# A change to a kernel

A Trainium2 kernel in raw Bass. Each change is traced through the code before it is run; then its result is given, and at the end why.

## The inputs

From the reference program:

~~~python
kernel_name = 'mk_adaln_d1_jaxref_r4_8d4f0b'
~~~

The reference program's inputs, by name, type and shape:

~~~text
L0_attn_x: float32 [8, 512, 256]
L0_attn_Wq: float32 [256, 256]
L0_attn_bq: float32 [256]
L0_attn_Wk: float32 [256, 256]
L0_attn_bk: float32 [256]
L0_attn_Wv: float32 [256, 256]
L0_attn_bv: float32 [256]
L0_attn_Wo: float32 [256, 256]
L0_attn_bo: float32 [256]
L0_ffn_weight: float32 [256, 256]
L0_ffn_bias: float32 [256]
L0_c: float32 [8, 256]
L0_wmod: float32 [256, 1536]
~~~

## The kernel

This version passes the check below. Parts that the changes do not touch are left out, as marked.

~~~python
from contextlib import ExitStack
import concourse.bass as bass
from concourse import mybir
ALU = mybir.AluOpType
ACT = mybir.ActivationFunctionType
F32 = mybir.dt.float32
F32R = mybir.dt.float32r
F8 = mybir.dt.float8e4
I32 = mybir.dt.int32
AX_X = mybir.AxisListType.X
P = 128
HEADS = 16
LN_EPS = 1e-5
BLOCK = 32
FP6_MAX = 7.5
MX_EPS = 1e-30
TO_E4M3 = 64.0
TIE_DOWN = -(2.0 ** -21) / TO_E4M3
def adaln_block(nc, x, wq, bq, wk, bk, wv, bv, wo, bo, wf, bf, cond, wmod, out):
    B, L, D = x.shape
    NT = L // P
    NC = D // P
    DH = D // HEADS
    HC = HEADS // NC
    INV_SCALE = 1.0 / float(DH) ** 0.5
    NB = D // BLOCK
    MODS = wmod.shape[1] // D
    assert P % DH == 0 and L == 512 and D == 256
    OFFS = [0]
    while 2 * max(OFFS[-1], 1) < L or OFFS[-1] == 0:
        OFFS.append(max(1, 2 * OFFS[-1]))
    NO = len(OFFS)
    assert NO == 10
    SLOT = [2 * (n % 4) + n // 4 for n in range(8)] + [8, 10]
    NS = 11
    REST = NS
    SLOTS = NS + 1
    SCOL = 192
    CHUNKS = SLOTS // 4
    QK_POOL = [3, 6, 7, 9]
    QK_DVE = [n for n in range(NO) if n not in QK_POOL]
    V_EARLY = 4
    V_AT, HT_AT, XDT_AT, FFN_AT, SUM_AT, QKP_AT = [0, 0, 1, 2], 1, 6, [8, 8, 9, 9], [2, 3, 4], [5, 5, 10]
    QK_AT = {0: [4], 1: [5], 2: [8]}
    QUANT_AT, DEQUANT_AT, RESULT_AT = 3, 4, 9
    PV_POOL = [0, 2, 4, 6, 8]
    PV_DVE = [n for n in range(NO) if n not in PV_POOL]
    ORDER = [0, 1, REST] + list(range(2, NO))
    SETS = [[0, 1, 2, 3], [4, 5, 6, 7], [8, 9]]
    GABO, GA, GB, GBBF, CB, SB = range(6)
    NROWS, NATT = 6, 2
    rows_dram = nc.dram_tensor("mod_rows", [B, NROWS, D], F32, kind="Internal")
    cols_dram = nc.dram_tensor("mod_cols", [B, P, 2 * NC], F32, kind="Internal")
    with ExitStack() as ctx:
        def sb(name, shape, dt=F32):
            return ctx.enter_context(nc.sbuf_tensor(name, shape, dt))
        def sem(name):
            return ctx.enter_context(nc.semaphore(name))
        ps01, ps23, ps45, ps67 = (ctx.enter_context(nc.psum_tensor(f"ps{i}", [P, 2, 512], F32)) for i in range(4))
        ident = sb("ident", [P, P])
# ... lines 61 to 87 left out
        rows_att = sb("rows_att", [P, NATT, D])
        rows_ffn = sb("rows_ffn", [P, NROWS - NATT, D])
        cols = sb("cols", [P, 2 * NC])
        x_in = sb("x_in", [P, NT, D])
        x_norm = sb("x_norm", [P, NT, D])
# ... lines 93 to 97 left out
            .rearrange("p (s c) q -> p s c q", c=NC)
        vT = sb("vT", [P, NC, L])
        v_sum_next = sb("v_sum_next", [P, NC])
        v_sum = sb("v_sum", [P, NC])
        sum1, negmean1, sq1, var1, rstd1, shift1 = (sb(nm, [P, NT]) for nm in
                                                    ("sum1", "negmean1", "sq1", "var1", "rstd1", "shift1"))
        stats2 = sb("stats2", [P, NT, 6])
        mean2, diff2, var2, negmean2, rstd2, shift2 = (sb(nm, [P, NT]) for nm in
                                                       ("mean2", "diff2", "var2", "negmean2", "rstd2", "shift2"))
        prod = sb("prod", [P, NO, NC, L])
        s_sb = sb("s_sb", [P, L])
        s2_sb = sb("s2_sb", [64, L])
        mx = sb("mx", [P, NT, HEADS])
        mx0 = sb("mx0", [P, NT, HEADS])
        em = sb("em", [P, NT, HEADS])
# ... lines 113 to 123 left out
        x_res_b = sb("x_res_b", [P, NT, D])
        x1 = sb("x1", [P, NT, D])
        x1_b = sb("x1_b", [P, NT, D])
        x1_norm = sb("x1_norm", [P, NT, D])
# ... lines 128 to 140 left out
        s_spill = sem("modulation_spilled")
# ... lines 142 to 147 left out
        s_xin = sem("x_in_loaded")
        s_cols = sem("cols_loaded")
        s_rowsa = sem("attention_rows_loaded")
        s_rowsf = sem("ffn_rows_loaded")
        s_xres = sem("x_res_loaded")
        s_out = sem("out_stored")
        s_ln1 = sem("layer_norm1_act_step")
        s_var1 = sem("layer_norm1_variance_ready")
        s_rs1 = sem("layer_norm1_pool_step")
        s_ln2 = sem("layer_norm2_dve_step")
        s_var2 = sem("layer_norm2_variance_ready")
        s_rs2 = sem("layer_norm2_pool_step")
        s_xnorm = sem("x_norm_ready")
        s_hTp = sem("hT_in_psum")
        s_hT = sem("hT_ready")
        s_qkp = sem("qk_in_psum")
# ... lines 164 to 184 left out
        s_pv = sem("pv_product_done")
        s_pvadd = sem("pv_dve_step")
        s_pvpool = sem("pv_pool_added")
        s_o = sem("attention_out_ready")
        s_wog = sem("wo_gated")
        s_wfg = sem("wf_gated")
        s_xrb = sem("x_res_biased")
        s_yp = sem("y_in_psum")
        s_x1 = sem("x1_ready")
        s_x1b = sem("x1_biased")
        s_post = sem("post_dve_step")
        s_x1n = sem("x1_norm_ready")
        s_mod = sem("x1_norm_scaled")
        s_h2 = sem("h2_ready")
# ... lines 199 to 203 left out
        s_ffp = sem("ffn_in_psum")
        s_outb = sem("out_ready")
        CONST_SUM = 5 + 4 * NC
        CONST_BC = CONST_SUM + 3
        CONST_ALL = CONST_BC + NO - 1
        SETUP_COLS, SETUP_MOD, SETUP_WF, SETUP_ROWS = 6, 7, 13, 20
        NLN1, NRS1, NLN2, NRS2 = 3, 2, 3, 2
        NPOST = 3
        NSM = 5
        TILE = [(t // 2, (t % 2) * D) for t in range(NT)]
        QK_N, QP_N, PV_N = len(QK_DVE), len(QK_POOL), NO
        PP_N, PD_N = len(PV_POOL), len(PV_DVE)
        def by_token(ps):
            return ps[:, :, :].rearrange("p k (t c) -> p (k t) c", c=D)
        def over(small, n):
            return small.unsqueeze(2).broadcast_to([small.shape[0], small.shape[1], n])
        def iterations(eng, step):
            step(-2, True, False, False, False)
            step(-1, True, True, False, False)
            step(0, True, True, True, False)
            step(1, True, True, True, True)
            with eng.Fori(2, B - 2) as b:
                step(b, True, True, True, True)
            step(B - 2, False, True, True, True)
            step(B - 1, False, False, True, True)
            step(B, False, False, False, True)
        def first(b):
            return isinstance(b, int) and b == 0
        def b_is(b, value):
            return isinstance(b, int) and b == value
        block = ctx.enter_context(nc.Block())
        @block.sync
        def _(sp):
# ... lines 237 to 241 left out
            sp.dma_start(wmod_sb[:, :, 0:n_cols], wmod_v[:, :, 0:n_cols]).then_inc(s_wmod[0], 16)
            sp.dma_start(x_in[:, :, :], x[0].rearrange("(t p) c -> p t c", p=P)).then_inc(s_xin, 16)
            def weight(i):
                v = (wq, wk, wv, wo, wf)[i]
                sp.dma_start(w_raw[:, i, :, :], v.rearrange("(c p) k -> p c k", p=P)).then_inc(s_w_in[i], 16)
# ... lines 247 to 254 left out
            def loads(b):
                sp.wait_ge(s_xnorm, b)
                sp.dma_start(x_in[:, :, :], x[b].rearrange("(t p) c -> p t c", p=P)).then_inc(s_xin, 16)
            def col_loads(b):
                sp.wait_ge(s_hT, b)
                sp.dma_start(cols[:, :], cols_dram.ap()[b]).then_inc(s_cols, 16)
# ... lines 261 to 302 left out
        def _(pool):
            nc.gpsimd.memset(ident[:, :], 0.0).then_inc(s_const, 1)
            pool.wait_ge(s_const, 1)
            nc.gpsimd.affine_select(out=ident[:, :], in_=ident[:, :], compare_op=ALU.not_equal, fill=1.0, base=0,
                                    pattern=[[-1, P]], channel_multiplier=1).then_inc(s_const, 1)
            nc.gpsimd.memset(tie[:, :], TIE_DOWN).then_inc(s_const, 1)
            nc.gpsimd.memset(minus_half[:, :], -0.5).then_inc(s_const, 1)
            nc.gpsimd.memset(sel_sum[:, :, :, :], 1.0).then_inc(s_const, 1)
            pool.wait_ge(s_const, 5)
            n = 5
            for half_ in range(2):
                for c in range(NC):
# ... lines 315 to 318 left out
                    n += 1
                    pool.wait_ge(s_const, n)
                    nc.gpsimd.affine_select(out=v, in_=v, compare_op=ALU.is_ge, fill=0.0, base=DH - 1 - DH * base,
                                            pattern=[[DH, 32]], channel_multiplier=-1).then_inc(s_const, 1)
# ... lines 323 to 325 left out
            for part in range(2):
                pool.wait_ge(s_const, CONST_SUM + 1 + part)
                v = sel_bc_f[:, :, :, :].rearrange("p s c (g k) -> p s (c g) k", k=DH)
                nc.gpsimd.affine_select(out=v, in_=v, compare_op=ALU.not_equal, fill=1.0, base=-16 * part,
                                        pattern=[[-32, 4], [-1, HEADS], [0, DH]],
                                        channel_multiplier=1).then_inc(s_const, 1)
            for n in range(1, NO):
                nc.gpsimd.memset(prod[:, n, :, 0:OFFS[n]], 0.0).then_inc(s_const, 1)
            def gate_projection(b):
                pool.wait_ge(s_rowsa, 16 * b + 16)
                if first(b):
                    pool.wait_ge(s_wTe, 4)
                else:
                    pool.wait_ge(s_yp, b)
                nc.gpsimd.tensor_tensor(wo_g[:, :, :], wT[:, 3, :, :],
                                        rows_att[:, GA:GA + 1, :].broadcast_to([P, NC, D]), ALU.mult).then_inc(s_wog, 1)
            def bias_x(b):
                pool.wait_ge(s_xres, 16 * b + 16)
                if not first(b):
                    pool.wait_ge(s_x1, b)
                nc.gpsimd.tensor_tensor(x_res_b[:, :, :], x_res[:, :, :],
                                        rows_att[:, GABO:GABO + 1, :].broadcast_to([P, NT, D]),
                                        ALU.add).then_inc(s_xrb, 1)
            def ffn_row(i):
                return rows_ffn[:, i - NATT:i - NATT + 1, :]
            def gate_ffn(b):
                if first(b):
                    pool.wait_ge(s_wTe, 5)
                else:
                    pool.wait_ge(s_ffp, b)
                nc.gpsimd.tensor_tensor(wf_g[:, :, :], wT[:, 4, :, :],
                                        ffn_row(GB).broadcast_to([P, NC, D]), ALU.mult).then_inc(s_wfg, 1)
            def rstd_before(b):
                pool.wait_ge(s_var1, b + 1)
                nc.gpsimd.tensor_tensor(rstd1[:, :], var1[:, :], minus_half[:, :], ALU.pow).then_inc(s_rs1, 1)
                pool.wait_ge(s_rs1, NRS1 * b + 1)
                nc.gpsimd.tensor_tensor(shift1[:, :], negmean1[:, :], rstd1[:, :], ALU.mult).then_inc(s_rs1, 1)
            def rstd_after(b):
                pool.wait_ge(s_var2, b + 1)
                nc.gpsimd.tensor_tensor(rstd2[:, :], var2[:, :], minus_half[:, :], ALU.pow).then_inc(s_rs2, 1)
                pool.wait_ge(s_rs2, NRS2 * b + 1)
                nc.gpsimd.tensor_tensor(shift2[:, :], negmean2[:, :], rstd2[:, :], ALU.mult).then_inc(s_rs2, 1)
            def qk_product(b, n):
                o = OFFS[n]
                if n == QK_POOL[0]:
                    pool.wait_ge(s_qk, 2 * NC * (b + 1))
                    if not first(b):
                        pool.wait_ge(s_sp, b)
                nc.gpsimd.tensor_tensor(prod[:, n, :, o:L], qT[:, :, o:L], kT[:, :, 0:L - o],
                                        ALU.mult).then_inc(s_prodp, 1)
            def bias_x1(b):
                pool.wait_ge(s_x1, b + 1)
                nc.gpsimd.tensor_tensor(x1_b[:, :, :], x1[:, :, :], ffn_row(GBBF).broadcast_to([P, NT, D]),
                                        ALU.add).then_inc(s_x1b, 1)
            def modulate(b):
                pool.wait_ge(s_rowsf, 16 * b + 16)
                pool.wait_ge(s_x1n, b + 1)
                nc.gpsimd.tensor_tensor(x1_norm[:, :, :], x1_norm[:, :, :], ffn_row(CB).broadcast_to([P, NT, D]),
                                        ALU.mult).then_inc(s_mod, 1)
                pool.wait_ge(s_mod, b + 1)
                nc.gpsimd.tensor_tensor(h2[:, :, :], x1_norm[:, :, :], ffn_row(SB).broadcast_to([P, NT, D]),
                                        ALU.add).then_inc(s_h2, 1)
            def pv_add(b, j):
                n = PV_POOL[j + 1]
                o = OFFS[n]
                pool.wait_ge(s_pv, PV_N * b + n + 1)
                if j:
                    pool.wait_ge(s_pvpool, (PP_N - 1) * b + j)
                nc.gpsimd.tensor_tensor(acc_pool[:, :, o:L], acc_pool[:, :, o:L], pv_pool[:, j % 2, :, o:L],
                                        ALU.add).then_inc(s_pvpool, 1)
            def step(b, norm, pre, main, post):
                if pre:
                    qk_product(b + 1, QK_POOL[0])
                if norm and not main:
                    rstd_before(b + 2)
                if pre:
                    for n in QK_POOL[1:]:
                        qk_product(b + 1, n)
                if norm and main:
                    rstd_before(b + 2)
                if post:
                    rstd_after(b - 1)
                    modulate(b - 1)
                    bias_x1(b - 1)
                    gate_ffn(b - 1)
                if main:
                    pv_add(b, 0)
                    pv_add(b, 1)
                    gate_projection(b)
                    pv_add(b, 2)
                    pv_add(b, 3)
                    bias_x(b)
            iterations(pool, step)
        @block.tensor
        def _(pe):
            pe.wait_ge(s_const, 3)
            pe.wait_ge(s_cset, 3)
            for k in range(NC):
                mm = nc.tensor.transpose(ps23[:, 0, B * k:B * k + B], silu[:, P * k:P * k + P], ident[0:B, 0:B])
            mm.then_inc(s_pset, 1)
            def modulation(dst, j):
                for k in range(NC):
                    mm = nc.tensor.matmul(dst, siluT[:, k, :], wmod_sb[:, k, 512 * j:512 * j + 512],
                                          start=(k == 0), stop=(k == NC - 1))
                return mm
# ... lines 431 to 438 left out
            mm = nc.tensor.transpose(ps23[:, 1, 64:64 + 3 * NC], bias_rows[:, :], ident[0:3 * NC, 0:3 * NC])
            mm.then_inc(s_pset, 1)
            def weight_transposes(i):
                if i < 4:
                    pe.wait_ge(s_w_in[i], 16)
                if i == 3:
                    pe.wait_ge(s_wTe, 3)
                if i == 4:
                    pe.wait_ge(s_cset, SETUP_WF)
                ps = (ps01, ps67, ps45, ps45, ps67)[i]
                for k in range(NC):
                    for c in range(NC):
                        mm = nc.tensor.transpose(ps[:, k, P * c:P * c + P], w_raw[:, i, c, P * k:P * k + P],
                                                 ident[:, :])
                mm.then_inc(s_pset, 1)
            def other_modulation():
                pe.wait_ge(s_wmod[1], 16)
                pe.wait_ge(s_wTe, 2)
                modulation(ps67[0:B, 0, :], 1)
                modulation(ps67[0:B, 1, :], 2).then_inc(s_pset, 1)
            for i in range(3):
                weight_transposes(i)
            def h_transposes(b):
                pe.wait_ge(s_xnorm, b + 1)
                if first(b):
                    pe.wait_ge(s_cset, SETUP_COLS)
                else:
                    pe.wait_ge(s_vn, b)
                for t in range(NT):
                    for c in range(NC):
                        mm = nc.tensor.transpose(ps23[:, c, P * t:P * t + P], x_norm[:, t, P * c:P * c + P],
                                                 ident[:, :])
                mm.then_inc(s_hTp, 1)
# ... lines 472 to 484 left out
            def v_piece(b, piece):
                j, k = piece // NC, piece % NC
                if piece == 0:
                    if first(b):
                        pe.wait_ge(s_hT, 1)
                    else:
                        pe.wait_ge(s_d, b)
                mm = nc.tensor.matmul(ps23[:, j, :], wT[:, 2, k, P * j:P * j + P], hT[:, k, :],
                                      start=(k == 0), stop=(k == NC - 1))
                if piece == NC * NC - 1:
                    mm.then_inc(s_vp, 1)
            def head_sums(b, which):
# ... lines 497 to 506 left out
                if which == 2:
                    mm.then_inc(s_sp, 1)
            def scores_by_token(b, norm, post):
                pe.wait_ge(s_s, 2 * b + 2)
                if norm:
                    pe.wait_ge(s_hT, b + 2)
                if post:
                    pe.wait_ge(s_outb, b - 1)
                for t in range(NT):
                    col = SCOL * (t % 2)
                    nc.tensor.transpose(ps23[:, t // 2, col:col + P], s_sb[:, P * t:P * t + P], ident[:, :])
                    mm = nc.tensor.transpose(ps23[:, t // 2, col + P:col + SCOL], s2_sb[:, P * t:P * t + P],
                                             ident[0:64, 0:64])
                mm.then_inc(s_T, 1)
            def weight_rows(b, post):
                pe.wait_ge(s_lo, b + 1)
                for j in range(CHUNKS):
                    if j == 2 and post:
                        pe.wait_ge(s_x1, b)
                    dst = (ps45[:, 0, :], ps45[:, 1, :], ps67[:, 0, :])[j]
                    for t in range(NT):
                        mm = nc.tensor.transpose(
                            dst[:, P * t:P * t + P],
                            w_split[:, t, 4 * j:4 * j + 4, :, :].bitcast(F32).rearrange("p s a h -> p (s a h)"),
                            ident[:, :])
                    mm.then_inc(s_wrp, 1)
            def broadcast(b, k):
                s = REST if ORDER[k] == REST else SLOT[ORDER[k]]
                ps = (ps45, ps67)[k % 2]
                if k == 0 and first(b):
                    pe.wait_ge(s_selbc, 1)
                if k == 2 or k == 3:
                    pe.wait_ge(s_pv, PV_N * b + k - 1)
                if k == 4:
                    pe.wait_ge(s_acc0, b + 1)
                if k >= 5:
                    pe.wait_ge(s_pv, PV_N * b + k - 2)
                pe.wait_ge(s_wr, CHUNKS * b + max(s // 4 + 1, min(k + 2, CHUNKS)))
                for c in range(NC):
                    mm = nc.tensor.matmul(ps[:, c, :], sel_bc[:, s % 4, c, :], w_rows[:, s // 4, :],
                                          start=True, stop=True)
                mm.then_inc(s_bc, 1)
            def project(b):
                pe.wait_ge(s_o, b + 1)
                pe.wait_ge(s_wog, b + 1)
                for t, (k2, col) in enumerate(TILE):
                    for k in range(NC):
                        mm = nc.tensor.matmul(ps67[:, k2, col:col + D], acc[:, k, P * t:P * t + P], wo_g[:, k, :],
                                              start=(k == 0), stop=(k == NC - 1))
                mm.then_inc(s_yp, 1)
            def xd_transposes(b, norm, pre):
                pe.wait_ge(s_xd, b + 1)
                if norm:
                    pe.wait_ge(s_hT, b + 4)
                elif pre:
                    pe.wait_ge(s_vn, b + 3)
                for t in range(NT):
                    for c in range(NC):
                        mm = nc.tensor.transpose(ps23[:, c, P * t:P * t + P], xd[:, t, P * c:P * c + P], ident[:, :])
                mm.then_inc(s_xdTp, 1)
            def ffn(b, t):
                if t == 0:
                    pe.wait_ge(s_xdT, b + 1)
                    pe.wait_ge(s_wfg, b + 1)
                k2, col = TILE[t]
                for k in range(NC):
                    mm = nc.tensor.matmul(ps23[:, k2, col:col + D], xdT[:, k, P * t:P * t + P], wf_g[:, k, :],
                                          start=(k == 0), stop=(k == NC - 1))
                if t == NT - 1:
                    mm.then_inc(s_ffp, 1)
            def step(b, norm, pre, main, post):
                if post:
# ... lines 579 to 608 left out
                    fill[NO] += [lambda: qk(b + 2, 2 * NC - 1)]
                for k in range(len(ORDER)):
                    if main:
                        broadcast(b, k)
                    for f in fill[k]:
                        f()
                if b_is(b, -1):
                    weight_transposes(4)
            iterations(pe, step)
        def evacuate_qk(act, b, j):
            act.wait_ge(s_qkp, 2 * NC * b + j + 1)
            if j == 0 and first(b):
                act.wait_ge(s_cset, SETUP_COLS)
            nc.scalar.activation((qT, kT)[j // NC][:, j % NC, :], ps01[:, j % NC, :], ACT.Identity,
                                 bias=bias_cols[:, j:j + 1]).then_inc(s_qk, 1)
        def evacuate_v(act, b):
            if not first(b):
                act.wait_ge(s_v, 2 * b)
            act.wait_ge(s_vp, b + 1)
            for c in range(NC):
                ins = nc.scalar.activation(v_next[:, c, :], ps23[:, c, :], ACT.Identity,
                                           bias=bias_cols[:, 2 * NC + c:2 * NC + c + 1],
                                           accum_out=v_sum_next[:, c:c + 1])
            ins.then_inc(s_vn, 1)
        @block.scalar
        def _(act):
            act.wait_ge(s_small, 64)
            nc.scalar.activation(cond_e[:, :], cond_sb[:, :], ACT.Exp, scale=-1.0).then_inc(s_aset, 1)
            act.wait_ge(s_pset, 1)
            nc.scalar.activation(siluT[:, :, :], ps23[:, 0, 0:NC * B].rearrange("p (k b) -> p k b", b=B),
                                 ACT.Copy).then_inc(s_aset, 1)
            def evacuate_weight(i):
                act.wait_ge(s_pset, 4 + i + (i >= 3))
                ps = (ps01, ps67, ps45, ps45, ps67)[i]
                nc.scalar.activation(wT[:, i, :, :], ps[:, :, 0:D], ACT.Copy).then_inc(s_wTe, 1)
            def norm(src, dst, rstd, shift, done):
                for t in range(NT):
                    ins = nc.scalar.activation(dst[:, t, :], src[:, t, :], ACT.Identity,
                                               scale=rstd[:, t:t + 1], bias=shift[:, t:t + 1])
                ins.then_inc(done, 1)
            def statistics_before(b):
                act.wait_ge(s_xin, 16 * b + 16)
                if not first(b):
                    act.wait_ge(s_hTp, b)
                for t in range(NT):
                    ins = nc.scalar.activation(x_norm[:, t, :], x_in[:, t, :], ACT.Identity,
                                               accum_out=sum1[:, t:t + 1])
                ins.then_inc(s_ln1, 1)
                act.wait_ge(s_ln1, NLN1 * b + 1)
                nc.scalar.activation(negmean1[:, :], sum1[:, :], ACT.Copy, scale=-1.0 / D).then_inc(s_ln1, 1)
                act.wait_ge(s_ln1, NLN1 * b + 2)
                for t in range(NT):
                    ins = nc.scalar.activation(x_norm[:, t, :], x_in[:, t, :], ACT.Square, bias=negmean1[:, t:t + 1],
                                               accum_out=sq1[:, t:t + 1])
                ins.then_inc(s_ln1, 1)
                act.wait_ge(s_ln1, NLN1 * b + 3)
                nc.scalar.activation(var1[:, :], sq1[:, :], ACT.Copy, scale=1.0 / D, bias=LN_EPS).then_inc(s_var1, 1)
            def norm_before(b):
                act.wait_ge(s_rs1, NRS1 * (b + 1))
                norm(x_in, x_norm, rstd1, shift1, s_xnorm)
            def norm_after(b):
                act.wait_ge(s_rs2, NRS2 * (b + 1))
                if not first(b):
                    act.wait_ge(s_h2, b)
                norm(x1, x1_norm, rstd2, shift2, s_x1n)
            def h_modulated(b):
                act.wait_ge(s_hTp, b + 1)
                if first(b):
                    act.wait_ge(s_cset, SETUP_COLS)
                    mod_cols = cols8[:, 0, :]
                else:
                    act.wait_ge(s_cols, 16 * b)
                    mod_cols = cols
                if not first(b):
                    act.wait_ge(s_vp, b)
                for c in range(NC):
                    ins = nc.scalar.activation(hT[:, c, :], ps23[:, c, :], ACT.Identity,
                                               scale=mod_cols[:, NC + c:NC + c + 1], bias=mod_cols[:, c:c + 1])
                ins.then_inc(s_hT, 1)
            def step(b, norm, pre, main, post):
                if main:
                    act.wait_ge(s_vn, b + 1)
                    if not first(b):
                        act.wait_ge(s_pv, PV_N * b)
                    nc.scalar.activation(vT[:, :, :], v_next[:, :, :], ACT.Copy).then_inc(s_v, 1)
                    if not first(b):
                        act.wait_ge(s_acc0, b)
                    nc.scalar.activation(v_sum[:, :], v_sum_next[:, :], ACT.Copy).then_inc(s_v, 1)
                    act.wait_ge(s_max, b + 1)
                    nc.scalar.activation(em[:, :, :], mx0[:, :, :], ACT.Exp, scale=-INV_SCALE).then_inc(s_em, 1)
                    act.wait_ge(s_d, b + 1)
                    nc.scalar.activation(e[:, :, :, :], d[:, :, :, :], ACT.Exp, scale=INV_SCALE).then_inc(s_e, 1)
                if norm:
                    statistics_before(b + 2)
                if main:
                    act.wait_ge(s_w, b + 1)
                    nc.scalar.activation(w_split[:, :, :, 0, :], w[:, :, :, :], ACT.Copy).then_inc(s_hi, 1)
                if pre:
                    evacuate_v(act, b + 1)
                if main:
                    for j in range(CHUNKS):
                        act.wait_ge(s_wrp, CHUNKS * b + j + 1)
                        src = (ps45[:, 0, :], ps45[:, 1, :], ps67[:, 0, :])[j]
                        nc.scalar.activation(w_rows[:, j, :], src, ACT.Copy).then_inc(s_wr, 1)
                if norm:
                    norm_before(b + 2)
                if b_is(b, -2):
                    for i in range(3):
                        evacuate_weight(i)
                    act.wait_ge(s_const, CONST_BC)
                    nc.scalar.activation(sel_bc[:, :, :, :], sel_bc_f[:, :, :, :], ACT.Copy).then_inc(s_selbc, 1)
                if b_is(b, -1):
                    evacuate_weight(3)
                if post:
                    norm_after(b - 1)
                if main:
                    act.wait_ge(s_bc, (NO + 1) * b + ORDER.index(REST) + 1)
                    for c in range(NC):
                        ins = nc.scalar.activation(acc[:, c, :], ps45[:, c, :], ACT.Copy, scale=v_sum[:, c:c + 1])
                    ins.then_inc(s_acc0, 1)
                if norm:
                    h_modulated(b + 2)
                if pre:
                    act.wait_ge(s_sp, b + 2)
                    nc.scalar.activation(s_sb[:, :], ps01[:, 0, :], ACT.Copy).then_inc(s_s, 1)
                    nc.scalar.activation(s2_sb[:, :], ps01[0:64, 1, :], ACT.Copy).then_inc(s_s, 1)
                if post:
                    act.wait_ge(s_const, 3)
                    act.wait_ge(s_z, b)
                    nc.scalar.activation(q8[:, :], zq[:, :], ACT.Identity, bias=tie[:, 0:1],
                                         saturate=False).then_inc(s_q8, 1)
                    act.wait_ge(s_xdTp, b)
                    for c in range(NC):
                        ins = nc.scalar.activation(xdT[:, c, :], ps23[:, c, :], ACT.Copy)
                    ins.then_inc(s_xdT, 1)
                if norm:
                    for j in range(2 * NC):
# ... lines 746 to 750 left out
        def _(dve):
            def chain(s, per, b):
                k = [0]
                def link(ins):
                    k[0] += 1
                    ins.then_inc(s, 1)
                    dve.wait_ge(s, per * b + k[0])
                return link, k
# ... lines 759 to 797 left out
                link(nc.vector.scalar_tensor_tensor(out=rows8[:, GA:GB + 1, :], in0=sgn[:, :, :], scalar=-1.0,
                                                    in1=mag[:, :, :], op0=ALU.add, op1=ALU.mult))
                dve.wait_ge(s_brow, 32)
                link(nc.vector.tensor_tensor(rows8[:, GABO:GBBF + 1:GBBF - GABO, :], rows8[:, GA:GB + 1, :],
                                             brow[:, :, :], ALU.mult))
                assert k[0] == SETUP_ROWS
            def variance_after(b):
                link, k = chain(s_ln2, NLN2, b)
                dve.wait_ge(s_x1, b + 1)
                for t in range(NT):
                    nc.vector.bn_stats(stats2[:, t, :], x1[:, t, :])
                link(nc.vector.engine_nop())
                nc.vector.tensor_tensor(mean2[:, :], stats2[:, :, 1], stats2[:, :, 4], ALU.add)
                nc.vector.tensor_tensor(diff2[:, :], stats2[:, :, 1], stats2[:, :, 4], ALU.subtract)
                link(nc.vector.tensor_tensor(var2[:, :], stats2[:, :, 2], stats2[:, :, 5], ALU.add))
                nc.vector.tensor_scalar(negmean2[:, :], mean2[:, :], -0.5, None, ALU.mult)
                nc.vector.tensor_scalar(var2[:, :], var2[:, :], 1.0 / D, LN_EPS, ALU.mult, ALU.add)
                link(nc.vector.scalar_tensor_tensor(out=diff2[:, :], in0=diff2[:, :], scalar=0.25, in1=diff2[:, :],
                                                    op0=ALU.mult, op1=ALU.mult))
                nc.vector.tensor_tensor(var2[:, :], var2[:, :], diff2[:, :], ALU.add).then_inc(s_var2, 1)
                assert k[0] == NLN2
            def qk_product(b, n):
                if n == QK_DVE[0]:
                    dve.wait_ge(s_qk, 2 * NC * (b + 1))
                    if not first(b):
                        dve.wait_ge(s_sp, b)
                o = OFFS[n]
                nc.vector.tensor_tensor(prod[:, n, :, o:L], qT[:, :, o:L], kT[:, :, 0:L - o],
                                        ALU.mult).then_inc(s_prod, 1)
            def residual(b):
                dve.wait_ge(s_yp, b + 1)
                dve.wait_ge(s_xrb, b + 1)
                if not first(b):
                    dve.wait_ge(s_x1b, b)
                nc.vector.tensor_tensor(x1[:, :, :], by_token(ps67), x_res_b[:, :, :], ALU.add).then_inc(s_x1, 1)
            def block_maxima(b):
                dve.wait_ge(s_h2, b + 1)
                nc.vector.tensor_reduce(amax[:, :], h2[:, :, :].rearrange("p t (g k) -> p (t g) k", k=BLOCK), AX_X,
                                        ALU.max, apply_absolute_value=True).then_inc(s_post, 1)
            def quantise(b):
                link, k = chain(s_post, NPOST, b)
# ... lines 839 to 846 left out
                nc.vector.tensor_tensor(zq[:, :].rearrange("p (g k) -> p g k", k=BLOCK),
                                        h2[:, :, :].rearrange("p t (g k) -> p (t g) k", k=BLOCK),
                                        over(mx_inv[:, :], BLOCK), ALU.mult).then_inc(s_z, 1)
            def dequantise(b):
                dve.wait_ge(s_const, 1)
                dve.wait_ge(s_q8, b + 1)
                nc.vector.tensor_tensor(xd[:, :, :].rearrange("p t (g k) -> p (t g) k", k=BLOCK),
                                        q8[:, :].rearrange("p (g k) -> p g k", k=BLOCK),
                                        over(mx_scale[:, :], BLOCK), ALU.mult).then_inc(s_xd, 1)
            def result(b):
                dve.wait_ge(s_ffp, b + 1)
                dve.wait_ge(s_x1b, b + 1)
                if not first(b):
                    dve.wait_ge(s_out, 16 * b)
                nc.vector.tensor_tensor(outb[:, :, :], by_token(ps23), x1_b[:, :, :], ALU.add).then_inc(s_outb, 1)
            def scores_view(k2, order):
                v = ps23[:, k2, 0:2 * SCOL].rearrange("p (t s h) -> p t s h", t=2, h=HEADS)[:, :, 0:NS, :]
                return v.rearrange(f"p t s h -> {order}")
# ... lines 865 to 878 left out
            def per_head(v, n):
                return v[:, :, :].unsqueeze(2).broadcast_to([P, NT, n, HEADS])
# ... lines 881 to 895 left out
            def softmax_low(b):
                dve.wait_ge(s_hi, b + 1)
                nc.vector.tensor_tensor(w_split[:, :, :, 1, :], w[:, :, :, :],
                                        w_split[:, :, :, 0, :].bitcast(F32), ALU.subtract).then_inc(s_lo, 1)
            def pv(b, between):
                link, k = chain(s_pvadd, PD_N, b)
                jp = 0
                for n in range(NO):
                    o = OFFS[n]
                    k_pos = ORDER.index(n)
                    ps = (ps45, ps67)[k_pos % 2]
                    dve.wait_ge(s_bc, (NO + 1) * b + k_pos + 1)
                    if n == 0:
                        dve.wait_ge(s_v, 2 * b + 1)
                        dst = acc_pool
                        if not first(b):
                            dve.wait_ge(s_o, b)
                    elif n in PV_POOL:
                        dst = pv_pool[:, jp % 2]
                        if jp >= 2:
                            dve.wait_ge(s_pvpool, (PP_N - 1) * b + jp - 1)
                        jp += 1
                    else:
                        dst = pv_dve
                    dst = dst[:, :, :]
                    nc.vector.tensor_tensor(dst[:, :, o:L], ps[:, :, o:L], vT[:, :, 0:L - o],
                                            ALU.mult).then_inc(s_pv, 1)
                    between(n)
                    if n in PV_DVE:
                        if n == PV_DVE[0]:
                            dve.wait_ge(s_acc0, b + 1)
                        dve.wait_ge(s_pv, PV_N * b + n + 1)
                        link(nc.vector.tensor_tensor(acc[:, :, o:L], acc[:, :, o:L], pv_dve[:, :, o:L], ALU.add))
                dve.wait_ge(s_pvpool, (PP_N - 1) * (b + 1))
                nc.vector.tensor_tensor(acc[:, :, :], acc[:, :, :], acc_pool[:, :, :], ALU.add).then_inc(s_o, 1)
            def step(b, norm, pre, main, post):
                def between(n):
                    if pre:
                        for m in QK_AT.get(n, []):
                            qk_product(b + 1, m)
                    if post and n == QUANT_AT:
                        block_maxima(b - 1)
                        quantise(b - 1)
                    if post and n == DEQUANT_AT:
                        dequantise(b - 1)
                    if post and n == RESULT_AT:
                        result(b - 1)
# ... lines 943 to 948 left out
                if pre:
                    qk_product(b + 1, QK_DVE[1])
                if main:
                    softmax_low(b)
                if pre:
                    qk_product(b + 1, QK_DVE[2])
                if post:
                    residual(b - 1)
                    variance_after(b - 1)
                if main:
                    pv(b, between)
                else:
                    for n in range(NO):
                        between(n)
                if b_is(b, -1):
                    setup_after()
            iterations(dve, step)
_INS = ["L0_attn_x", "L0_attn_Wq", "L0_attn_bq", "L0_attn_Wk", "L0_attn_bk", "L0_attn_Wv", "L0_attn_bv", "L0_attn_Wo",
        "L0_attn_bo", "L0_ffn_weight", "L0_ffn_bias", "L0_c", "L0_wmod"]
def kernel(**inputs):
# ... lines 969 to 973 left out
    for name in _INS:
        a = np.ascontiguousarray(inputs[name])
        arrays[f"in_{name}"] = a
        args.append(nc.dram_tensor(f"in_{name}", a.shape, mybir.dt.from_np(a.dtype), kind="ExternalInput").ap())
    out = nc.dram_tensor("out_x", arrays["in_L0_attn_x"].shape, F32, kind="ExternalOutput").ap()
# ... lines 979 to 982 left out
~~~

## The check

Each version is built for the chip and then run in the instruction-level simulator with its race detector on. The run must end, and the outputs must be finite and agree with the reference within bounds. A version can fail by a data race, a semaphore race, a deadlock, NaN or inf, wrong values, a read of memory that it has not written, or a refusal by the build. The simulator fills memory that was never written with NaN and refuses most reads of bytes that still belong to an earlier tile. The race detector takes semaphore waits and drains, with what follows from them, as order. Queue order serves between TensorE's matmuls and transposes, except in the row-tile case below; on another engine it does not order a compute instruction's write after an earlier compute instruction's read, whatever the distance. It also counts as data races, when nothing orders them, two engines on one PSUM bank and 32-partition quadrant, reads included; two matmuls from different row tiles of one tiling mode into one bank and quadrant; and two Pool instructions in which different Q7 cores both read or both write the same 16 partitions, the cores being counted from each operand's start partition. A wait on an engine's compute instruction covers its earlier compute instructions. Most reads of SBUF or PSUM bytes last written under another tensor's name are refused, padding included.

## Change 1, to the kernel above

~~~diff
--- before.py
+++ after.py
@@ -40,7 +40,7 @@
     QK_POOL = [3, 6, 7, 9]
     QK_DVE = [n for n in range(NO) if n not in QK_POOL]
     V_EARLY = 4
-    V_AT, HT_AT, XDT_AT, FFN_AT, SUM_AT, QKP_AT = [0, 0, 1, 2], 1, 6, [8, 8, 9, 9], [2, 3, 4], [5, 5, 10]
+    V_AT, HT_AT, XDT_AT, FFN_AT, SUM_AT, QKP_AT = [0, 0, 1, 2], 4, 6, [8, 8, 9, 9], [2, 3, 4], [5, 5, 10]
     QK_AT = {0: [4], 1: [5], 2: [8]}
     QUANT_AT, DEQUANT_AT, RESULT_AT = 3, 4, 9
     PV_POOL = [0, 2, 4, 6, 8]
@@ -101,9 +101,8 @@
         v_sum = sb("v_sum", [P, NC])
         sum1, negmean1, sq1, var1, rstd1, shift1 = (sb(nm, [P, NT]) for nm in
                                                     ("sum1", "negmean1", "sq1", "var1", "rstd1", "shift1"))
-        stats2 = sb("stats2", [P, NT, 6])
-        mean2, diff2, var2, negmean2, rstd2, shift2 = (sb(nm, [P, NT]) for nm in
-                                                       ("mean2", "diff2", "var2", "negmean2", "rstd2", "shift2"))
+        sum2, negmean2, sq2, var2, rstd2, shift2 = (sb(nm, [P, NT]) for nm in
+                                                    ("sum2", "negmean2", "sq2", "var2", "rstd2", "shift2"))
         prod = sb("prod", [P, NO, NC, L])
         s_sb = sb("s_sb", [P, L])
         s2_sb = sb("s2_sb", [64, L])
@@ -151,10 +150,11 @@
         s_rowsf = sem("ffn_rows_loaded")
         s_xres = sem("x_res_loaded")
         s_out = sem("out_stored")
+        s_sum1 = sem("layer_norm1_sums_ready")
         s_ln1 = sem("layer_norm1_act_step")
         s_var1 = sem("layer_norm1_variance_ready")
         s_rs1 = sem("layer_norm1_pool_step")
-        s_ln2 = sem("layer_norm2_dve_step")
+        s_ln2 = sem("layer_norm2_act_step")
         s_var2 = sem("layer_norm2_variance_ready")
         s_rs2 = sem("layer_norm2_pool_step")
         s_xnorm = sem("x_norm_ready")
@@ -189,7 +189,8 @@
         s_wog = sem("wo_gated")
         s_wfg = sem("wf_gated")
         s_xrb = sem("x_res_biased")
-        s_yp = sem("y_in_psum")
+        s_xrp = sem("x_res_in_psum")
+        s_yp = sem("x1_in_psum")
         s_x1 = sem("x1_ready")
         s_x1b = sem("x1_biased")
         s_post = sem("post_dve_step")
@@ -207,7 +208,7 @@
         CONST_BC = CONST_SUM + 3
         CONST_ALL = CONST_BC + NO - 1
         SETUP_COLS, SETUP_MOD, SETUP_WF, SETUP_ROWS = 6, 7, 13, 20
-        NLN1, NRS1, NLN2, NRS2 = 3, 2, 3, 2
+        NLN, NRS = 2, 2
         NPOST = 3
         NSM = 5
         TILE = [(t // 2, (t % 2) * D) for t in range(NT)]
@@ -332,7 +333,6 @@
             for n in range(1, NO):
                 nc.gpsimd.memset(prod[:, n, :, 0:OFFS[n]], 0.0).then_inc(s_const, 1)
             def gate_projection(b):
-                pool.wait_ge(s_rowsa, 16 * b + 16)
                 if first(b):
                     pool.wait_ge(s_wTe, 4)
                 else:
@@ -340,9 +340,10 @@
                 nc.gpsimd.tensor_tensor(wo_g[:, :, :], wT[:, 3, :, :],
                                         rows_att[:, GA:GA + 1, :].broadcast_to([P, NC, D]), ALU.mult).then_inc(s_wog, 1)
             def bias_x(b):
+                pool.wait_ge(s_rowsa, 16 * b + 16)
                 pool.wait_ge(s_xres, 16 * b + 16)
                 if not first(b):
-                    pool.wait_ge(s_x1, b)
+                    pool.wait_ge(s_xrp, b)
                 nc.gpsimd.tensor_tensor(x_res_b[:, :, :], x_res[:, :, :],
                                         rows_att[:, GABO:GABO + 1, :].broadcast_to([P, NT, D]),
                                         ALU.add).then_inc(s_xrb, 1)
@@ -358,12 +359,12 @@
             def rstd_before(b):
                 pool.wait_ge(s_var1, b + 1)
                 nc.gpsimd.tensor_tensor(rstd1[:, :], var1[:, :], minus_half[:, :], ALU.pow).then_inc(s_rs1, 1)
-                pool.wait_ge(s_rs1, NRS1 * b + 1)
+                pool.wait_ge(s_rs1, NRS * b + 1)
                 nc.gpsimd.tensor_tensor(shift1[:, :], negmean1[:, :], rstd1[:, :], ALU.mult).then_inc(s_rs1, 1)
             def rstd_after(b):
                 pool.wait_ge(s_var2, b + 1)
                 nc.gpsimd.tensor_tensor(rstd2[:, :], var2[:, :], minus_half[:, :], ALU.pow).then_inc(s_rs2, 1)
-                pool.wait_ge(s_rs2, NRS2 * b + 1)
+                pool.wait_ge(s_rs2, NRS * b + 1)
                 nc.gpsimd.tensor_tensor(shift2[:, :], negmean2[:, :], rstd2[:, :], ALU.mult).then_inc(s_rs2, 1)
             def qk_product(b, n):
                 o = OFFS[n]
@@ -399,13 +400,20 @@
                 if norm and not main:
                     rstd_before(b + 2)
                 if pre:
-                    for n in QK_POOL[1:]:
+                    for n in QK_POOL[1:3]:
                         qk_product(b + 1, n)
+                if post:
+                    rstd_after(b - 1)
+                if pre:
+                    for n in QK_POOL[3:]:
+                        qk_product(b + 1, n)
+                if main:
+                    bias_x(b)
+                if post:
+                    modulate(b - 1)
                 if norm and main:
                     rstd_before(b + 2)
                 if post:
-                    rstd_after(b - 1)
-                    modulate(b - 1)
                     bias_x1(b - 1)
                     gate_ffn(b - 1)
                 if main:
@@ -414,7 +422,6 @@
                     gate_projection(b)
                     pv_add(b, 2)
                     pv_add(b, 3)
-                    bias_x(b)
             iterations(pool, step)
         @block.tensor
         def _(pe):
@@ -546,13 +553,21 @@
                     mm = nc.tensor.matmul(ps[:, c, :], sel_bc[:, s % 4, c, :], w_rows[:, s // 4, :],
                                           start=True, stop=True)
                 mm.then_inc(s_bc, 1)
+            def residual(b):
+                pe.wait_ge(s_xrb, b + 1)
+                pe.wait_ge(s_pv, PV_N * b + ORDER[NO - 1] + 1)
+                for k2 in range(2):
+                    mm = nc.tensor.matmul(ps67[:, k2, :].rearrange("p (t c) -> p t c", c=D), ident[:, :],
+                                          x_res_b[:, 2 * k2:2 * k2 + 2, :], start=True, stop=False,
+                                          skip_group_check=True)
+                mm.then_inc(s_xrp, 1)
             def project(b):
                 pe.wait_ge(s_o, b + 1)
                 pe.wait_ge(s_wog, b + 1)
                 for t, (k2, col) in enumerate(TILE):
                     for k in range(NC):
                         mm = nc.tensor.matmul(ps67[:, k2, col:col + D], acc[:, k, P * t:P * t + P], wo_g[:, k, :],
-                                              start=(k == 0), stop=(k == NC - 1))
+                                              start=False, stop=(k == NC - 1), skip_group_check=True)
                 mm.then_inc(s_yp, 1)
             def xd_transposes(b, norm, pre):
                 pe.wait_ge(s_xd, b + 1)
@@ -612,6 +627,8 @@
                         broadcast(b, k)
                     for f in fill[k]:
                         f()
+                if main:
+                    residual(b)
                 if b_is(b, -1):
                     weight_transposes(4)
             iterations(pe, step)
@@ -646,6 +663,16 @@
                     ins = nc.scalar.activation(dst[:, t, :], src[:, t, :], ACT.Identity,
                                                scale=rstd[:, t:t + 1], bias=shift[:, t:t + 1])
                 ins.then_inc(done, 1)
+            def statistics(src, junk, sums, negmean, squares, variance, s_step, b, done):
+                nc.scalar.activation(negmean[:, :], sums[:, :], ACT.Copy, scale=-1.0 / D).then_inc(s_step, 1)
+                act.wait_ge(s_step, NLN * b + 1)
+                for t in range(NT):
+                    ins = nc.scalar.activation(junk[:, t, :], src[:, t, :], ACT.Square, bias=negmean[:, t:t + 1],
+                                               accum_out=squares[:, t:t + 1])
+                ins.then_inc(s_step, 1)
+                act.wait_ge(s_step, NLN * b + 2)
+                nc.scalar.activation(variance[:, :], squares[:, :], ACT.Copy, scale=1.0 / D,
+                                     bias=LN_EPS).then_inc(done, 1)
             def statistics_before(b):
                 act.wait_ge(s_xin, 16 * b + 16)
                 if not first(b):
@@ -653,23 +680,25 @@
                 for t in range(NT):
                     ins = nc.scalar.activation(x_norm[:, t, :], x_in[:, t, :], ACT.Identity,
                                                accum_out=sum1[:, t:t + 1])
-                ins.then_inc(s_ln1, 1)
-                act.wait_ge(s_ln1, NLN1 * b + 1)
-                nc.scalar.activation(negmean1[:, :], sum1[:, :], ACT.Copy, scale=-1.0 / D).then_inc(s_ln1, 1)
-                act.wait_ge(s_ln1, NLN1 * b + 2)
+                ins.then_inc(s_sum1, 1)
+                act.wait_ge(s_sum1, b + 1)
+                statistics(x_in, x_norm, sum1, negmean1, sq1, var1, s_ln1, b, s_var1)
+            def x1_and_statistics(b):
+                act.wait_ge(s_yp, b + 1)
+                if not first(b):
+                    act.wait_ge(s_x1b, b)
+                    act.wait_ge(s_h2, b)
                 for t in range(NT):
-                    ins = nc.scalar.activation(x_norm[:, t, :], x_in[:, t, :], ACT.Square, bias=negmean1[:, t:t + 1],
-                                               accum_out=sq1[:, t:t + 1])
-                ins.then_inc(s_ln1, 1)
-                act.wait_ge(s_ln1, NLN1 * b + 3)
-                nc.scalar.activation(var1[:, :], sq1[:, :], ACT.Copy, scale=1.0 / D, bias=LN_EPS).then_inc(s_var1, 1)
+                    ins = nc.scalar.activation(x1[:, t, :], by_token(ps67)[:, t, :], ACT.Identity,
+                                               accum_out=sum2[:, t:t + 1])
+                ins.then_inc(s_x1, 1)
+                act.wait_ge(s_x1, b + 1)
+                statistics(x1, x1_norm, sum2, negmean2, sq2, var2, s_ln2, b, s_var2)
             def norm_before(b):
-                act.wait_ge(s_rs1, NRS1 * (b + 1))
+                act.wait_ge(s_rs1, NRS * (b + 1))
                 norm(x_in, x_norm, rstd1, shift1, s_xnorm)
             def norm_after(b):
-                act.wait_ge(s_rs2, NRS2 * (b + 1))
-                if not first(b):
-                    act.wait_ge(s_h2, b)
+                act.wait_ge(s_rs2, NRS * (b + 1))
                 norm(x1, x1_norm, rstd2, shift2, s_x1n)
             def h_modulated(b):
                 act.wait_ge(s_hTp, b + 1)
@@ -698,8 +727,10 @@
                     nc.scalar.activation(em[:, :, :], mx0[:, :, :], ACT.Exp, scale=-INV_SCALE).then_inc(s_em, 1)
                     act.wait_ge(s_d, b + 1)
                     nc.scalar.activation(e[:, :, :, :], d[:, :, :, :], ACT.Exp, scale=INV_SCALE).then_inc(s_e, 1)
-                if norm:
+                if norm and not main:
                     statistics_before(b + 2)
+                if post:
+                    x1_and_statistics(b - 1)
                 if main:
                     act.wait_ge(s_w, b + 1)
                     nc.scalar.activation(w_split[:, :, :, 0, :], w[:, :, :, :], ACT.Copy).then_inc(s_hi, 1)
@@ -710,7 +741,7 @@
                         act.wait_ge(s_wrp, CHUNKS * b + j + 1)
                         src = (ps45[:, 0, :], ps45[:, 1, :], ps67[:, 0, :])[j]
                         nc.scalar.activation(w_rows[:, j, :], src, ACT.Copy).then_inc(s_wr, 1)
-                if norm:
+                if norm and not main:
                     norm_before(b + 2)
                 if b_is(b, -2):
                     for i in range(3):
@@ -726,6 +757,9 @@
                     for c in range(NC):
                         ins = nc.scalar.activation(acc[:, c, :], ps45[:, c, :], ACT.Copy, scale=v_sum[:, c:c + 1])
                     ins.then_inc(s_acc0, 1)
+                if norm and main:
+                    statistics_before(b + 2)
+                    norm_before(b + 2)
                 if norm:
                     h_modulated(b + 2)
                 if pre:
@@ -801,21 +835,6 @@
                 link(nc.vector.tensor_tensor(rows8[:, GABO:GBBF + 1:GBBF - GABO, :], rows8[:, GA:GB + 1, :],
                                              brow[:, :, :], ALU.mult))
                 assert k[0] == SETUP_ROWS
-            def variance_after(b):
-                link, k = chain(s_ln2, NLN2, b)
-                dve.wait_ge(s_x1, b + 1)
-                for t in range(NT):
-                    nc.vector.bn_stats(stats2[:, t, :], x1[:, t, :])
-                link(nc.vector.engine_nop())
-                nc.vector.tensor_tensor(mean2[:, :], stats2[:, :, 1], stats2[:, :, 4], ALU.add)
-                nc.vector.tensor_tensor(diff2[:, :], stats2[:, :, 1], stats2[:, :, 4], ALU.subtract)
-                link(nc.vector.tensor_tensor(var2[:, :], stats2[:, :, 2], stats2[:, :, 5], ALU.add))
-                nc.vector.tensor_scalar(negmean2[:, :], mean2[:, :], -0.5, None, ALU.mult)
-                nc.vector.tensor_scalar(var2[:, :], var2[:, :], 1.0 / D, LN_EPS, ALU.mult, ALU.add)
-                link(nc.vector.scalar_tensor_tensor(out=diff2[:, :], in0=diff2[:, :], scalar=0.25, in1=diff2[:, :],
-                                                    op0=ALU.mult, op1=ALU.mult))
-                nc.vector.tensor_tensor(var2[:, :], var2[:, :], diff2[:, :], ALU.add).then_inc(s_var2, 1)
-                assert k[0] == NLN2
             def qk_product(b, n):
                 if n == QK_DVE[0]:
                     dve.wait_ge(s_qk, 2 * NC * (b + 1))
@@ -824,12 +843,6 @@
                 o = OFFS[n]
                 nc.vector.tensor_tensor(prod[:, n, :, o:L], qT[:, :, o:L], kT[:, :, 0:L - o],
                                         ALU.mult).then_inc(s_prod, 1)
-            def residual(b):
-                dve.wait_ge(s_yp, b + 1)
-                dve.wait_ge(s_xrb, b + 1)
-                if not first(b):
-                    dve.wait_ge(s_x1b, b)
-                nc.vector.tensor_tensor(x1[:, :, :], by_token(ps67), x_res_b[:, :, :], ALU.add).then_inc(s_x1, 1)
             def block_maxima(b):
                 dve.wait_ge(s_h2, b + 1)
                 nc.vector.tensor_reduce(amax[:, :], h2[:, :, :].rearrange("p t (g k) -> p (t g) k", k=BLOCK), AX_X,
@@ -952,9 +965,6 @@
                     softmax_low(b)
                 if pre:
                     qk_product(b + 1, QK_DVE[2])
-                if post:
-                    residual(b - 1)
-                    variance_after(b - 1)
                 if main:
                     pv(b, between)
                 else:
~~~

### Trace

1. Hunks in order.
- HT_AT goes 1→4.
- stats2, mean2 and diff2 go; sum2 and sq2 come, each [P,4].
- s_sum1 and s_xrp are added. s_ln2 and s_x1 now belong to ACT.
- NLN=NRS=2 replaces 3,2,3,2.
- Pool: the s_rowsa wait moves to bias_x, bias_x waits s_xrp, and bias_x and rstd_after move earlier. rstd_before follows modulate when main holds.
- PE: residual(b) writes x_res_b into ps67 after the broadcasts, and project uses start=False.
- ACT: statistics is shared, x1_and_statistics reads ps67, and statistics_before/norm_before move behind acc0 when main holds.
- DVE: variance_after and residual go.

2. Semaphore counts. In statistics, negmean adds one to s_step and the last Square adds one. For b=0 the waits are 1 and 2, for b=1 they are 3 and 4. Two per batch matches NLN=2. s_sum1 gives one per batch against wait b+1. Pool adds two to s_rs1 and s_rs2; waits NRS*b+1 and NRS*(b+1) fit.

3. Residual in PSUM: are the bits right? `ps67[:, k2, :]` viewed as [P,2,256] is 512 fp32, one bank. start=True for k2=0 and k2=1 clears and then sets every column of its own bank. Per the Trainium skill's PSUM page, a matmul without first_mm adds where the bit is set. All four TILE regions in project use start=False, so both k passes add onto x_res_b. ident.T @ x_res_b is x_res_b. Both operands are SBUF fp32 by `sb`'s default, K=128, N=512, which is legal. The group check is waived on both sides. No second start=True in these banks falls between.

4. Does residual overwrite data still being read? ORDER is [0,1,11,2,3,4,5,6,7,8,9]. k=9 is n=8 and uses ps67. The wait is s_pv ≥ 10b+9, exactly DVE's product n=8. DVE then reads ps45 for n=9, a different bank. Closed by `pe.wait_ge(s_pv, PV_N * b + ORDER[NO - 1] + 1)`.

5. ps67 after project. ACT waits s_yp ≥ b+1, then reads. weight_rows(b) at j=2 waits s_x1 ≥ b, which is x1(b-1) from ACT. Broadcast k=1 comes behind it on PE. b=0 has post false and no earlier x1. At step B main is false, while residual(B-1) already ran in step B-1. Counts hold.

6. x_res_b: bias_x(b) waits s_xrp ≥ b, meaning residual(b-1) has read it. residual(b) waits s_xrb ≥ b+1. Both directions are ordered.

7. s_x1 used to come from DVE and carried DVE's history. Does bias_x1(b-1) now overwrite x1_b while result(b-2) reads it? s_x1=b needs s_yp=b, which needs s_o=b. DVE issues s_o of pv(b-1) after between(9), where result(b-2) sits. A wait on an engine's compute instruction covers its earlier compute instructions, so this closes. The same chain covers h2: quantise(b-2) runs at n=3 of pv(b-1), before that s_o.

8. ACT buffers. x1(b) is rewritten after s_x1b ≥ b and s_h2 ≥ b. The second follows s_x1n ≥ b, so norm's reads of x1 are done too. x1_norm as junk: modulate has read it by s_h2. negmean2 and var2: Pool's rstd_after precedes modulate, hence is covered by s_h2. sum2 is read after `act.wait_ge(s_x1, b + 1)`, sq2 after step 2 of s_ln2. norm rewriting x1_norm after Square is ordered through s_ln2, s_var2 and s_rs2. rstd2/shift2 are rewritten after s_var2, behind the old norm.

9. Layer norm 1: x_norm is written by Identity, then by Square after the s_sum1 wait. negmean1 is rewritten behind the former s_rs1 wait. The s_hTp wait still guards x_norm.

10. Deadlock at a middle step b. ACT's x1_and_statistics(b-1) needs project(b-1), needing s_o=b and s_wog=b from step b-1. PE's project must precede weight_rows, since that waits s_x1. Its exact line is left out. Pool: qk 3,6,7, then rstd_after(b-1) waits ACT's var2, then qk 9, then bias_x(b) waits s_xrp=b from step b-1's end. modulate(b-1) waits s_x1n, issued by ACT before acc0. rstd_before(b+2) waits s_var1 after acc0, which needs broadcast k=2, needing only s_pv 10b+1. No cycle.

11. PE fill[4]: h_transposes(b+2) waits s_xnorm=b+3. Broadcasts 0..4 are already issued; with HT_AT=1 PE would have blocked before k=2 and acc0 would never arrive, so 4 is required. k=4 waits s_acc0, issued before statistics_before. DVE reaches n=6 needing pv_add(b,0), after rstd_before on Pool, which is free by then. xd_transposes at 6 waits s_hT=b+3, obtained after fill[4]. qk at 5 also follows. h_transposes' write of ps23 is guarded by s_vn. Closed.

12. Edge trips. For b=-2 and -1 the `norm and not main` branches keep the old order, and Pool's matches. At B-2 norm is false and no statistics_before is issued. At B only post runs: rstd_after, modulate, bias_x1 and gate_ffn follow with their waits.

13. gate_projection lost its s_rowsa wait. bias_x(b) on the same queue in the same step waits 16b+16 before it, so the read is covered. The reverse: rows_att(b+1) must not land before gate_projection(b) reads GA. bias_x used to be last, so s_xrb ≥ b+1 alone covered both reads; now s_xrb comes before gate_projection. The SP wait for that load is in lines left out. If it names only s_xrb there is a race; if it also names s_wog there is none. Likewise SP's issue order of x_res(b) against x_in(b+3) is unseen: the former is now needed before norm_before(b+2). Both stay open.

14. DVE's removed waits, s_yp, s_xrb, s_x1b, its own s_x1 and the s_ln2 chain: DVE no longer touches ps67's y, x_res_b, x1 or var2. result still has its own s_x1b and s_ffp waits, and pv_pool slots are released by the s_pvpool wait at the end of pv. xd's earlier transposes are covered by s_ffp. Closed.

15. Weighing. No printed line gives a fault. The riskiest new access is residual's start=True write into ps67, closed by the s_pv and s_xrb waits; s_x1 changing engine is closed by s_o through s_yp. What remains is the unseen rows_att reload, which would be a data race, and SP's unseen issue order of x_res(b) against x_in(b+3). The forecast is a pass, with those doubts.

Verdict before the run: it passes the check (chance of passing: 66 in 100).

### Result

The version passed the check.

## Why change 1 passed

A near version failed with a data race:

~~~text
RaceCondition: Single-core race (core 0)
READ(rows_att) without proper synchronization with prior op WRITE(rows_att) that updates attention_rows_loaded to 16, but this READ only waited on attention_rows_loaded >= 0. The prior op is SDMA packets on HWDGE queue of SP (qSPDynamicHW) engines 0,1,2,3,4,5,6,7,8,9,10,11,12,13,14,15 (#19 on engine 0).
Prior Instruction I-76 :  SP DMACopy wait:S[modulation_spilled]>=32 out=[dt.float32@rows_att_set:[[512, 128], [1, 512]]] in=[dt.float32@mod_rows_set:[[0, 128], [1, 512]]] queue=qSPDynamicHW mode=Copy oob_is_err=True cce_op=AluOpType.bypass single_packet=False ant_dge_precooked=True  update:S[attention_rows_loaded]+=16
[cut]
~~~

From that version to this one:

~~~diff
--- before.py
+++ after.py
@@ -334,5 +334,4 @@
                 nc.gpsimd.memset(prod[:, n, :, 0:OFFS[n]], 0.0).then_inc(s_const, 1)
             def gate_projection(b):
-                pool.wait_ge(s_rowsa, 16 * b + 16)
                 if first(b):
                     pool.wait_ge(s_wTe, 4)
@@ -342,4 +341,5 @@
                                         rows_att[:, GA:GA + 1, :].broadcast_to([P, NC, D]), ALU.mult).then_inc(s_wog, 1)
             def bias_x(b):
+                pool.wait_ge(s_rowsa, 16 * b + 16)
                 pool.wait_ge(s_xres, 16 * b + 16)
                 if not first(b):
~~~

The change moves `bias_x(b)` ahead of the `pv_add` calls, so it becomes the first reader of `rows_att` in a step, with `gate_projection(b)` behind it. Before the change `gate_projection` came first, and its `pool.wait_ge(s_rowsa, 16 * b + 16)` covered both.

The near version kept that wait in `gate_projection`. Its message reports a READ of `rows_att` that "only waited on attention_rows_loaded >= 0" after DMA I-76, which raises the semaphore to 16. The reader is not named in the part shown, but the printed code has two reads of `rows_att`, and `gate_projection(0)` waits for 16 there, so it is `bias_x(0)` reading `GABO`. Its only load wait, on `s_xres`, names a different semaphore. Here that wait, which is for the other load, does not prove `rows_att` landed.

In this version `bias_x` has the wait: 16 for b=0, 32 for b=1. `gate_projection(b)` follows it on the Pool queue in the same step, so it needs no second wait for the same load. The deciding rule comes from the message and the DMA page: the reader of data loaded by an SP DMA must be behind a wait that proves the data landed, as a wait for the DMA's full count does.

The ps67 accumulation also holds. `residual` waits `s_pv` at 10b+9 and sets both banks with `start=True`. `project` adds with `start=False`. ACT reads after `s_yp`. A chip run: not run.

The trace in hindsight. Step 13 decided it: "bias_x(b) on the same queue in the same step waits 16b+16 before it". It closes the forward risk that the near version hit.

Step 10 has one false phrase: broadcast k=2 "needing only s_pv 10b+1". `broadcast` also waits `s_wr`: s is REST=11, so max(11//4+1, min(4, 3)) = 3 and the value is 3b+3. ACT issues those `w_rows` copies before acc0, so the finding of no cycle stands.

Step 11 overstates with "so 4 is required". Its argument shows only that `h_transposes` must come after broadcast k=2, which rules out `HT_AT` = 1 but not 2 or 3. The value 4 meets that condition, so the step's conclusion stands.

Step 10 rests on the unprinted place of project, and step 13 leaves the SP load waits and their order open. The pass settles both for the simulator: no race on the `rows_att` reload and no deadlock from the x_res and x_in order.

To carry over. When a reader of a DMA-loaded buffer is moved ahead of another reader on the same queue, check that the wait for that load moves to the new first reader. Check also that the reload waits for whichever reader is now last.
